# A change to a kernel

A Trainium2 kernel in Tile for eight cores. Each change is traced through the code before it is run; then its result is given, and at the end why.

## The inputs

From the reference program:

~~~python
kernel_name = 'mk_decoder_postln_d1_seqx_r4_0f22d7'
~~~

The reference program's inputs, by name, type and shape, before any split over the cores:

~~~text
x: bfloat16 [4, 512, 512]
ctx_2048: bfloat16 [4, 512, 512]
L0_attn_conv_w: bfloat16 [8192, 1, 4]
L0_attn_w_qkv: bfloat16 [512, 8192]
L0_attn_w_z: bfloat16 [512, 4096]
L0_attn_w_b: bfloat16 [512, 32]
L0_attn_w_a: bfloat16 [512, 32]
L0_attn_w_out: bfloat16 [4096, 512]
L0_attn_dt_bias: bfloat16 [32]
L0_attn_A_log: bfloat16 [32]
L0_attn_norm_w: bfloat16 [128]
L0_xattn_w: bfloat16 [512]
L0_xattn_u: bfloat16 [512]
L0_ffn_A: bfloat16 [64, 16, 512]
L0_ffn_B: bfloat16 [64, 512, 16]
L0_ffn_W: bfloat16 [512, 512]
L0_ffn_bias: bfloat16 [512]
~~~

## The kernel

This version passes the check below. Parts that the changes do not touch are left out, as marked.

~~~python
import numpy as np
import ml_dtypes
import concourse.bass as bass
from concourse import mybir
from concourse.libnrt import (
    PhysicalAddress,
    get_dma_mask_from_physical,
    logical_to_physical_core_id,
)
BF = mybir.dt.bfloat16
F = mybir.dt.float32
ACT = mybir.ActivationFunctionType
OP = mybir.AluOpType
AX = mybir.AxisListType.X
HV, HK = 16, 8
NCH = 4
GCLAMP = -88.0
MASKNEG = -30000.0
PAIRS = ("core_a", "core_b")
def input_shard_spec():
    return {
        "x": (PAIRS, None, None),
# ... lines 23 to 32 left out
def _consts():
    p = np.arange(128)
    ident = np.eye(128, dtype=np.float32)
    l1 = np.zeros((128, 4, 16), np.float32)
    for j in range(4):
        l1[(p // 16) == 2 * j + 1, j, :] = -1.0
    l2 = np.zeros((128, 2, 32), np.float32)
    for j in range(2):
        l2[(p // 32) == 2 * j + 1, j, :] = -1.0
    sel = np.zeros((128, 16), np.float32)
    for q in range(3):
        for h in range(16):
            sel[32 * q + h, h] = 1.0
    cb = np.concatenate([ident, l1.reshape(128, 64), l2.reshape(128, 64), sel], axis=1)
    maske = np.where(p[None, :] >= p[:, None], 0.0, MASKNEG).astype(np.float32)
    cols = np.zeros((128, 8), np.float32)
    cols[:, 0] = 1e-6
    cols[:, 1] = 1e-5
    cols[:, 2] = -0.5
    cols[:, 4:6] = 1.0
    cols[32:48, 4] = -1.0
    cols[:, 3] = 1.0
    eye16 = np.tile(np.eye(16, dtype=np.float32).reshape(1, 256), (128, 1))
    cf = np.concatenate([ident, maske, cols, eye16], axis=1)
    return cb.astype(ml_dtypes.bfloat16), cf
def _bc(ap, shape):
    return ap.to_broadcast(shape)
def kernel(tc, ins, outs):
    nc = tc.nc
    V, S, G, T, SY = nc.vector, nc.scalar, nc.gpsimd, nc.tensor, nc.sync
# ... lines 63 to 67 left out
    scr1 = [nc.dram_tensor(f"scr1{i}", [128, 2, 16, 16], BF) for i in range(2)]
    scrT = [nc.dram_tensor(f"scrT{i}", [128, 2, 16, 16], BF) for i in range(2)]
    scrU = [nc.dram_tensor(f"scrU{i}", [128, 2, 16, 16], BF) for i in range(2)]
    par_sy = SY.partition_id() % 2
    par_v = V.partition_id() % 2
    from contextlib import ExitStack, nullcontext
    es = ExitStack()
    P = es.enter_context(tc.sbuf_pool(name="pers", bufs=1))
    W = es.enter_context(tc.sbuf_pool(name="phW", bufs=3))
    ZS = es.enter_context(tc.sbuf_pool(name="phZ", bufs=2))
    ea = ExitStack()
    A = ea.enter_context(tc.sbuf_pool(name="phA", bufs=1))
    pools = [ea.enter_context(tc.psum_pool(name="psA", bufs=2)), {"mm": 2, "cv": 1, "tr": 2, "lv": 3}]
    def psum(tag, dt=F, shape=(128, 512)):
        return pools[0].tile(list(shape), dt, name=f"ps_{tag}", tag=tag, bufs=pools[1][tag])
    cb = P.tile([128, 128 + 64 + 64 + 16], BF, name="cb")
    cf = P.tile([128, 128 + 128 + 8 + 256], F, name="cf")
    xn = P.tile([128, 4, 512], BF, name="xn")
    xT = P.tile([128, 4, 512], BF, name="xT")
    cwn = A.tile([32, 512], BF, name="cwn")
    xv = x_in[0].rearrange("(t p) d -> p t d", p=128)
    SY.dma_start(out=xn[:, 0:2, :], in_=xv[:, 0:2, :])
    S.dma_start(out=cb[:], in_=cb_d[:, :])
    SY.dma_start(out=xn[:, 2:4, :], in_=xv[:, 2:4, :])
    wab = A.tile([128, 4, 48], BF, name="wab")
    V.memset(wab[:, :, 16:32], 0.0)
    S.dma_start(out=wab[:, :, 0:16], in_=ins["L0_attn_w_a"].rearrange("(k p) n -> p k n", p=128))
    S.dma_start(out=wab[:, :, 32:48], in_=ins["L0_attn_w_b"].rearrange("(k p) n -> p k n", p=128))
    hcol = A.tile([48, 2], BF, name="hcol")
    V.memset(hcol[:], 0.0)
    S.dma_start(out=hcol[0:16, 0:1], in_=ins["L0_attn_dt_bias"].rearrange("(p o) -> p o", o=1))
    S.dma_start(out=hcol[0:16, 1:2], in_=ins["L0_attn_A_log"].rearrange("(p o) -> p o", o=1))
    S.dma_start(out=cf[:], in_=cf_d[:, :])
    ident = cb[:, 0:128]
    m1 = cb[:, 128:192].rearrange("p (b c) -> p b c", b=4)
    m2 = cb[:, 192:256].rearrange("p (b c) -> p b c", b=2)
    sel3 = cb[:, 256:272]
    identf = cf[:, 0:128]
    maske = cf[:, 128:256]
    c_half = cf[:, 258:259]
    eye16 = cf[:, 264:520].rearrange("p (a b) -> p a b", a=16)
    wview = wqkv.rearrange("(k p) n -> p k n", p=128)
    zview = ins["L0_attn_w_z"].rearrange("(k p) n -> p k n", p=128)
    oview = ins["L0_attn_w_out"].rearrange("(h p) n -> p h n", p=128)
    def load_w(view, off):
        w = W.tile([128, 4, 512], BF, name="wch", tag="wch")
        SY.dma_start(out=w[:], in_=view[:, :, bass.ds(off, 512)] if not isinstance(off, int) else view[:, :, off:off + 512])
        return w
    cw = ins["L0_attn_conv_w"]
    wk = [load_w(wview, par_sy * 1024 + 2048)]
    for t0, n, off in ((0, 8, 0), (8, 8, 2048), (16, 16, 4096)):
        SY.dma_start(
            out=cwn[t0:t0 + n, :],
            in_=cw[bass.ds(par_sy * (n * 128) + off, n * 128), 0, :].rearrange("(t p) j -> t (p j)", p=128),
        )
    wk.append(load_w(wview, par_sy * 1024 + (2048 + 512)))
    wq = [load_w(wview, par_sy * 1024 + g * 512) for g in range(2)]
    Kn = P.tile([128, 8, 4, 128], BF, name="Kn")
    Qdec = P.tile([128, 16, 4, 128], BF, name="Qdec")
    AT = P.tile([128, 16, 4, 128], BF, name="AT")
    U = P.tile([128, 16, 4, 128], BF, name="U")
    Vn = P.tile([128, 16, 4, 128], BF, name="Vn")
    M = P.tile([128, 16, 4, 128], BF, name="MW")
    E = A.tile([128, 16, 4, 128], BF, name="E")
    WT = M
    eGc = P.tile([128, 16, 4], F, name="eGc")
    nEG = P.tile([128, 4, 16], F, name="nEG")
    pEG = P.tile([128, 4, 16], F, name="pEG")
    KTc = P.tile([128, 4, 16], F, name="KTc")
    epsq = P.tile([128, 4, 8], F, name="epsq")
    mh = P.tile([128, 16], F, name="mh")
    V.memset(mh[:], -0.5)
    def rsqrt_pool(dst, src, shape):
        mv_ = _bc(mh[:, 0:1], shape) if len(shape) == 2 else _bc(mh[:, 0:1].unsqueeze(2), shape)
        G.tensor_tensor(out=dst, in0=src, in1=mv_, op=OP.pow)
    R2 = ea.enter_context(tc.sbuf_pool(name="phR", bufs=2))
    KT = A.tile([128, 8, 4, 128], BF, name="KT")
    Tm = A.tile([128, 16, 4, 128], BF, name="Tm")
    colH = A.tile([128, 3, 4, 16], F, name="colH")
    wcv = A.tile([128, 4, 32], BF, name="wcv")
    pre = [A.tile([128, 515], BF, name=f"pre{i}") for i in range(3)]
    for t in pre:
        V.memset(t[:, 0:3], 0.0)
    G.memset(U[:], 0.0)
    for k in range(4):
        ps = psum("tr", BF)
# ... lines 154 to 157 left out
    GP = eg.enter_context(tc.sbuf_pool(name="phG", bufs=1))
    hc = GP.tile([48, 4], F, name="hc")
    V.tensor_copy(hc[:, 0:2], hcol[:])
    S.activation(out=hc[0:16, 2:3], in_=hc[0:16, 1:2], func=ACT.Exp)
    V.tensor_scalar(out=hc[0:16, 3:4], in0=hc[0:16, 2:3], scalar1=-1.0, scalar2=None, op0=OP.mult)
    rmask = GP.tile([16, 512], F, name="rmask")
    V.memset(rmask[:], 1.0)
    V.memset(rmask[:, ::128], 0.0)
    G3 = GP.tile([80, 512], BF, name="G3")
    G.memset(G3[:], 0.0)
    ps = psum("mm")
    for k in range(4):
        T.matmul(ps[0:48, :], wab[:, k, :], xT[:, k, :], start=(k == 0), stop=(k == 3))
    sp = GP.tile([48, 512], F, name="sp")
    S.activation(out=sp[:], in_=ps[0:48, :], func=ACT.Softplus, scale=cf[0:48, 260:261], bias=hc[:, 0:1])
    gt = GP.tile([16, 512], F, name="gt")
    V.tensor_scalar(out=gt[:], in0=sp[0:16, :], scalar1=hc[0:16, 3:4], scalar2=GCLAMP, op0=OP.mult, op1=OP.max)
    Gr = GP.tile([16, 512], F, name="Gr")
    V.tensor_tensor_scan(out=Gr[:], data0=rmask[:], data1=gt[:], initial=0.0, op0=OP.mult, op1=OP.add)
    r1 = GP.tile([16, 512], F, name="r1")
    r2 = GP.tile([16, 512], F, name="r2")
    mid = GP.tile([16, 512], BF, name="mid")
    Gc = GP.tile([16, 4, 128], F, name="Gc")
    G4 = Gr[:].rearrange("p (c t) -> p c t", c=4)
    ps = psum("tr")
    V.tensor_copy(G3[0:16, :], Gr[:])
    V.tensor_tensor(out=r1[:], in0=Gr[:], in1=G3[0:16, :], op=OP.subtract)
    V.tensor_copy(mid[:], r1[:])
    V.tensor_copy(G3[32:48, :], mid[:])
    V.tensor_tensor(out=r2[:], in0=r1[:], in1=mid[:], op=OP.subtract)
# ... lines 188 to 190 left out
    psb = psum("lv")
    for c in range(4):
        T.transpose(psb[:, c * 16:16 + c * 16], sp[32:48, c * 128:(c + 1) * 128], identf[32:48, 32:48])
    V.tensor_copy(colH[:, 1, :, :].rearrange("p c h -> p (c h)"), ps[:, 64:128])
    V.tensor_tensor(out=colH[:, 0, :, :].rearrange("p c h -> p (c h)"), in0=psb[:, 0:64],
                    in1=colH[:, 1, :, :].rearrange("p c h -> p (c h)"), op=OP.add)
    npre = [0]
    def diag_of(tile_idx):
        d = R2.tile([128, 4, 128], BF, name="dg", tag="dg", bufs=4)
        G.tensor_tensor(out=d[:], in0=_bc(ident.unsqueeze(1), [128, 4, 128]),
                        in1=_bc(wcv[:, :, tile_idx:tile_idx + 1], [128, 4, 128]), op=OP.mult)
        return d
    def after(ins):
        return tc.issue_after(ins.ins) if ins is not None else nullcontext()
    def proj_conv(w, j, tile_idx, dst, behind=None):
        ps = psum("mm")
        for k in range(4):
            T.matmul(ps[:], w[:, k, j * 128:(j + 1) * 128], xT[:, k, :], start=(k == 0), stop=(k == 3))
        pr = pre[npre[0] % 3]
        (S.copy if npre[0] % 2 else V.tensor_copy)(pr[:, 3:515], ps[:])
        npre[0] += 1
        d = diag_of(tile_idx)
        pc = psum("cv")
        for c in range(4):
            for q in range(4):
                T.matmul(pc[:, c * 128:(c + 1) * 128], pr[:, c * 128 + q:c * 128 + q + 128], d[:, q, :],
                         start=(q == 0), stop=(q == 3))
        with after(behind):
            return S.activation(out=dst, in_=pc[:].rearrange("p (c t) -> p c t", c=4), func=ACT.Silu)
    ps = psum("tr", BF)
    for j in range(4):
        T.transpose(ps[:, j * 32:(j + 1) * 32], cwn[:, j::4], ident[0:32, 0:32])
    V.tensor_copy(wcv[:].rearrange("p j t -> p (j t)"), ps[:, 0:128])
    def sumsq(dst, src, init):
        for c in range(4):
            jk = R2.tile([128, 128], BF, name="jk", tag="jk", bufs=2)
            V.tensor_tensor_reduce(out=jk[:], in0=src[:, c, :], in1=src[:, c, :], scale=1.0, scalar=init,
                                   op0=OP.mult, op1=OP.add, accum_out=dst[:, c:c + 1])
    ssk = A.tile([128, 8, 4], F, name="ssk")
    rsk = A.tile([128, 8, 4], F, name="rsk")
    ssq = A.tile([128, 8, 4], F, name="ssqq")
    for kh in range(8):
        last_silu = proj_conv(wk[kh // 4], kh % 4, 8 + kh, Kn[:, kh, :, :])
        sumsq(ssk[:, kh, :], Kn[:, kh, :, :], 1e-6)
        rsqrt_pool(rsk[:, kh, :], ssk[:, kh, :], [128, 4])
        V.tensor_tensor(out=Kn[:, kh, :, :], in0=Kn[:, kh, :, :],
                        in1=_bc(rsk[:, kh, :].unsqueeze(2), [128, 4, 128]), op=OP.mult)
    G.memset(Tm[:], 0.0)
    last_exp = None
    with after(last_silu):
        S.activation(out=nEG[:], in_=colH[:, 1, :, :], func=ACT.Exp)
    V.tensor_copy(pEG[:], nEG[:])
    V.tensor_scalar(out=nEG[:], in0=nEG[:], scalar1=-1.0, scalar2=None, op0=OP.mult)
    g3c = GP.tile([80, 16, 4], BF, name="g3c")
    V.tensor_tensor(out=g3c[:], in0=_bc(sel3[0:80, :].unsqueeze(2), [80, 16, 4]),
                    in1=_bc(G3[:, 127::128].unsqueeze(1), [80, 16, 4]), op=OP.mult)
    on80 = GP.tile([80, 128], BF, name="on80")
    V.memset(on80[:], 1.0)
    ps = psum("tr")
    T.matmul(ps[:, 0:64], on80[:], g3c[:].rearrange("p h c -> p (h c)"), start=True, stop=True)
    with after(last_silu):
        S.activation(out=eGc[:].rearrange("p h c -> p (h c)"), in_=ps[:, 0:64], func=ACT.Exp)
    L = None
    for kh in range(8):
        for h in (2 * kh, 2 * kh + 1):
            ps = psum("lv")
            T.matmul(ps[:], _bc(sel3[0:80, h:h + 1], [80, 128]), G3[:], start=True, stop=True)
            arg = R2.tile([128, 4, 128], F, name="arg", tag="f2k", bufs=2)
            for c in range(4):
                V.scalar_tensor_tensor(
                    out=arg[:, c, :], in0=ps[:, c * 128:(c + 1) * 128], scalar=colH[:, 0, c, h:h + 1],
                    in1=maske, op0=OP.subtract, op1=OP.min)
            with after(last_silu):
                last_exp = S.activation(out=E[:, h, :, :], in_=arg[:], func=ACT.Exp)
        ps = psum("tr", BF)
        for c in range(4):
            T.transpose(ps[:, c * 128:(c + 1) * 128], Kn[:, kh, c, :], ident)
# ... lines 268 to 272 left out
        V.tensor_tensor(out=M[:, sl, :, :].rearrange("p h c t -> p h (c t)"),
                        in0=_bc(pk[:].unsqueeze(1), [128, 2, 512]),
                        in1=E[:, sl, :, :].rearrange("p h c t -> p h (c t)"), op=OP.mult)
# ... lines 276 to 282 left out
    V.tensor_tensor(out=Gcm[:], in0=_bc(G4[:, :, 127:128], [16, 4, 128]), in1=G4, op=OP.subtract)
    ps = psum("tr")
    for c in range(4):
        T.transpose(ps[:, c * 16:c * 16 + 16], Gcm[:, c, :], identf[0:16, 0:16])
    V.tensor_tensor(out=colH[:, 2, :, :].rearrange("p c h -> p (c h)"), in0=colH[:, 0, :, :].rearrange("p c h -> p (c h)"),
                    in1=colH[:, 1, :, :].rearrange("p c h -> p (c h)"), op=OP.subtract)
    V.tensor_tensor(out=colH[:, 2, :, :].rearrange("p c h -> p (c h)"), in0=ps[:, 0:64],
                    in1=colH[:, 2, :, :].rearrange("p c h -> p (c h)"), op=OP.subtract)
    with after(last_silu):
        last_exp = S.activation(out=KTc[:], in_=colH[:, 2, :, :], func=ACT.Exp)
    eg.close()
    L = ea.enter_context(tc.sbuf_pool(name="phL", bufs=1, reuse_waits="tile"))
    for hf in range(2):
        Mb = L.tile([128, 2, 16, 16], BF, name="Mb", tag="Mb", bufs=2)
        SY.dma_start(out=Mb[:], in_=scr1[hf][:])
        T32 = L.tile([128, 2, 16, 16], F, name="T32", tag="T32", bufs=2)
        tmp = L.tile([128, 2, 16, 16], F, name="tmp", tag="tmp", bufs=1)
# ... lines 300 to 306 left out
        Tb = L.tile([128, 2, 16, 16], BF, name="Tb", tag="Tb", bufs=2)
        Ub = L.tile([128, 2, 16, 16], BF, name="Ub", tag="Ub", bufs=2)
        V.tensor_copy(Tb[:], T32[:])
        V.tensor_copy(Ub[:], T32[:].rearrange("p c i j -> p c j i"))
        SY.dma_start(out=scrT[hf][:], in_=Tb[:])
        SY.dma_start(out=scrU[hf][:], in_=Ub[:])
# ... lines 313 to 317 left out
    for kh in range(8):
        Qn = R2.tile([128, 4, 128], BF, name="Qn", tag="Qn", bufs=2)
        proj_conv(wq[kh // 4], kh % 4, kh, Qn[:], last_exp)
        sumsq(ssq[:, kh, :], Qn[:], 0.0)
        QT = R2.tile([128, 4, 128], BF, name="QT", tag="QT", bufs=2)
        ps = psum("tr", BF)
# ... lines 324 to 330 left out
        V.tensor_tensor(out=AT[:, sl, :, :].rearrange("p h c t -> p h (c t)"),
                        in0=_bc(pq[:].unsqueeze(1), [128, 2, 512]),
                        in1=E[:, sl, :, :].rearrange("p h c t -> p h (c t)"), op=OP.mult)
        for h in (2 * kh, 2 * kh + 1):
            qd = R2.tile([128, 3, 128], BF, name="qd", tag="qd", bufs=2)
            G.tensor_tensor(out=qd[:], in0=Qn[:, 1:4, :], in1=_bc(pEG[:, 1:4, h:h + 1], [128, 3, 128]), op=OP.mult)
            ps = psum("tr", BF)
            for c in range(3):
                T.transpose(ps[:, c * 128:(c + 1) * 128], qd[:, c, :], ident)
            S.copy(Qdec[:, h, 1:4, :], ps[:, 0:384].rearrange("p (c t) -> p c t", c=3))
    V.tensor_scalar(out=epsq[:], in0=ssq[:].rearrange("p k c -> p c k"), scalar1=1.28e-4, scalar2=1.28e-10, op0=OP.mult, op1=OP.add)
    Zb = [[L.tile([128, 8, 128], BF, name=f"z{l}{i}") for i in range(2)] for l in range(3)]
# ... lines 343 to 345 left out
    for g in range(8):
        sl = slice(2 * g, 2 * g + 2)
        Kd = R2.tile([128, 2, 3, 128], BF, name="Kd", tag="Kd", bufs=2)
        G.tensor_tensor(out=Kd[:], in0=_bc(Kn[:, g:g + 1, 1:4, :], [128, 2, 3, 128]),
                        in1=_bc(nEG[:, 1:4, sl].rearrange("p c h -> p h c").unsqueeze(3), [128, 2, 3, 128]), op=OP.mult)
# ... lines 351 to 353 left out
        for l, b in ((0, 16), (1, 32), (2, 64)):
            nb = 64 // b
            Z = Zb[l][g % 2]
# ... lines 357 to 386 left out
        for r in range(2):
            h = 2 * g + r
            pw = psum("tr")
            for c in range(1, 4):
                T.matmul(pw[:, (c - 1) * 128:c * 128], Kd[:, r, c - 1, :], U[:, h, c, :], start=True, stop=True)
            S.copy(WT[:, h, 1:4, :], pw[:, 0:384].rearrange("p (c t) -> p c t", c=3))
    for g in range(4):
        w = load_w(wview, par_sy * 2048 + (4096 + g * 512))
        for j in range(4):
            h = g * 4 + j
            proj_conv(w, j, 16 + h, Vn[:, h, :, :], last_exp)
    def z_chunk(c):
        zs = ZS.tile([128, 16, 128], BF, name="zs", tag="zs")
        for g in range(4):
            w = load_w(zview, g * 512)
            ps = psum("mm")
            for k in range(4):
                T.matmul(ps[:], xT[:, k, c * 128:(c + 1) * 128], w[:, k, :], start=(k == 0), stop=(k == 3))
            S.activation(out=zs[:, g * 4:(g + 1) * 4, :], in_=ps[:].rearrange("p (h d) -> p h d", h=4), func=ACT.Silu)
        return zs
    with after(last_exp):
        zsc = z_chunk(0)
    ea.close()
    with ExitStack() as eb:
        pools[:] = [eb.enter_context(tc.psum_pool(name="psB", bufs=2)), {"mm": 2, "cv": 2, "tr": 2, "lv": 2}]
        B1 = eb.enter_context(tc.sbuf_pool(name="phB", bufs=1, reuse_waits="tile"))
        B2 = eb.enter_context(tc.sbuf_pool(name="phB2", bufs=2, reuse_waits="tile"))
        nw = B1.tile([128, 1], BF, name="nw")
        SY.dma_start(out=nw[:], in_=ins["L0_attn_norm_w"].rearrange("(p o) -> p o", o=1))
        nwf = B1.tile([128, 1], F, name="nwf")
        V.tensor_copy(nwf[:], nw[:])
        uwn = B1.tile([128, 2, 2], BF, name="uwn")
        SY.dma_start(out=uwn[:, 0, :], in_=ins["L0_xattn_w"].rearrange("(i p) -> p i", p=128))
        SY.dma_start(out=uwn[:, 1, :], in_=ins["L0_xattn_u"].rearrange("(i p) -> p i", p=128))
        uw = B1.tile([128, 2, 2], F, name="uw")
        V.tensor_copy(uw[:], uwn[:])
        cx = B2.tile([128, 4, 256], BF, name="cx", tag="stage")
        SY.dma_start(out=cx[:], in_=ins["ctx_2048"][0].rearrange("(t p) d -> p t d", p=128))
        vT = B1.tile([128, 2, 512], BF, name="vT")
        bias = B1.tile([1, 512], BF, name="bias")
        SY.dma_start(out=bias[:], in_=ins["L0_ffn_bias"].rearrange("(o j) -> o j", o=1))
        ones = B1.tile([1, 128], BF, name="ones")
        V.memset(ones[:], 1.0)
        aT = B1.tile([128, 4, 1024], BF, name="aT")
        Bt = B1.tile([128, 8, 512], BF, name="Bt")
        wT = B1.tile([128, 4, 512], BF, name="wT")
        def vT_prep():
            for i in range(2):
                ps = psum("tr", BF)
                for t in range(4):
                    T.transpose(ps[:, t * 128:(t + 1) * 128], cx[:, t, i * 128:(i + 1) * 128], ident)
                V.tensor_copy(vT[:, i, :], ps[:])
        def ffn_prep():
            aview = ins["L0_ffn_A"].rearrange("a r h -> (a r) h").rearrange("(k p) h -> p k h", p=128)
            bview = ins["L0_ffn_B"].rearrange("a (q p) r -> q p a r", p=128)
            for half in range(2):
                An = B2.tile([128, 4, 512], BF, name="An", tag="stage")
                SY.dma_start(out=An[:], in_=aview[:, half * 4:half * 4 + 4, :])
                for k in range(4):
                    ps = psum("tr", BF)
                    for q in range(4):
                        T.transpose(ps[:, q * 128:(q + 1) * 128], An[:, q, k * 128:(k + 1) * 128], ident)
                    (S.copy if half else V.tensor_copy)(aT[:, k, half * 512:(half + 1) * 512], ps[:])
            for half in range(2):
                Bn = B2.tile([128, 2, 64, 16], BF, name="Bn", tag="stage")
                for q in range(2):
                    SY.dma_start(out=Bn[:, q, :, :], in_=bview[half * 2 + q])
                for q in range(2):
                    for kg in range(2):
                        ps = psum("tr", BF)
                        for k in range(4):
                            T.transpose(ps[:, k * 128:(k + 1) * 128],
                                        Bn[:, q, (kg * 4 + k) * 8:(kg * 4 + k + 1) * 8, :].rearrange("p a r -> p (a r)"), ident)
                        o = (half * 2 + q) * 128
                        (S.copy if kg else V.tensor_copy)(Bt[:, kg * 4:kg * 4 + 4, o:o + 128], ps[:].rearrange("p (k t) -> p k t", k=4))
            Wn = B2.tile([128, 4, 512], BF, name="Wn", tag="stage")
            SY.dma_start(out=Wn[:], in_=ins["L0_ffn_W"].rearrange("(k p) h -> p k h", p=128))
            for k in range(4):
                ps = psum("tr", BF)
                for q in range(4):
                    T.transpose(ps[:, q * 128:(q + 1) * 128], Wn[:, q, k * 128:(k + 1) * 128], ident)
                (S.copy if k % 2 else V.tensor_copy)(wT[:, k, :], ps[:])
        recv = [B1.tile([128, 512], BF, name=f"recv{c}") for c in range(4)]
        part = [B2.tile([128, 512], BF, name=f"part{c}", tag="part", bufs=1) for c in range(4)]
        sx = [B1.tile([128, 2, 2, 256], F, name=f"sx{g}") for g in range(2)]
        sown = [B1.tile([128, 2, 256], F, name=f"sown{g}") for g in range(2)]
        fin = [nc.dram_tensor(f"fin{g}", [8, 128, 512], BF) for g in range(2)]
        fo = [B1.tile([128, 512], BF, name=f"fo{g}") for g in range(2)]
        stq = [None]
        St1 = B1.tile([128, 16, 128], BF, name="St1")
        opq = {}
        def scan_buf(nm, c, init):
            if c == 0:
                opq[nm] = B1.tile([128, 2, 129], F, name=nm)
                V.memset(opq[nm][:, :, 0:1], init)
            else:
                V.tensor_copy(opq[nm][:, :, 0:1], opq[nm][:, :, 128:129])
            return opq[nm]
        cc = eb.enter_context(tc.collective(
            replica_groups=[list(range(8))],
            shared_outs=[t[:] for t in (*recv, *sx, *fin)], sems=8))
        def peer_send(dst, src, sem, slot=None, self_too=False):
            n = None
            for arm in tc.SwitchCoreId([mybir.EngineType.Pool], n=512):
# ... lines 491 to 503 left out
        def layernorm_stats(src):
            st = B2.tile([128, 6], F, name="bst")
            V.bn_stats(st[:], src)
            mv = B2.tile([128, 2], F, name="mv")
            V.bn_aggr(mv[:], st[:])
            rstd = B2.tile([128, 1], F, name="rstd")
            V.tensor_scalar(out=rstd[:], in0=mv[:, 1:2], scalar1=1e-5, scalar2=None, op0=OP.add)
            rsqrt_pool(rstd[:], rstd[:], [128, 1])
            return mv, rstd
        def delta_chunk(c, zs):
            onT = B2.tile([128, 16, 128], BF, name="onT", bufs=1)
            ssq = B2.tile([128, 16], F, name="ssq")
            rr = B2.tile([128, 16], F, name="rr")
# ... lines 517 to 520 left out
            for q in range(4):
                hs = slice(4 * q, 4 * q + 4)
                ks = slice(2 * q, 2 * q + 2)
                if c < 3:
                    Kt = B2.tile([128, 4, 128], BF, name="Kt")
# ... lines 526 to 529 left out
                    if c > 0:
                        Sd = B2.tile([128, 4, 128], BF, name="Sd")
# ... lines 532 to 534 left out
                for i in range(4):
                    h = 4 * q + i
                    T.matmul(pd[:, i * 128:(i + 1) * 128], U[:, h, c, :], Vn[:, h, c, :], start=True, stop=(c == 0))
                    if c > 0:
                        T.matmul(pd[:, i * 128:(i + 1) * 128], WT[:, h, c, :], So[:, h, :], start=False, stop=True)
                D = Vn[:, hs, c, :]
                S.copy(D, pd[:].rearrange("p (h d) -> p h d", h=4))
                if c < 3:
                    pst = psum("lv")
                    if c > 0:
                        T.matmul(pst[:], ident, Sd[:].rearrange("p h d -> p (h d)"), start=True, stop=False)
                    for i in range(4):
                        T.matmul(pst[:, i * 128:(i + 1) * 128], Kt[:, i, :], D[:, i, :], start=(c == 0), stop=(c == 0 or i == 3))
                    S.copy(Sn[:, hs, :], pst[:].rearrange("p (h d) -> p h d", h=4))
                po = psum("cv")
                for i in range(4):
# ... lines 551 to 557 left out
                for i in range(4):
                    h = 4 * q + i
                    jk = B2.tile([128, 128], BF, name=f"jk{q % 2}", tag=f"jk{q % 2}")
# ... lines 561 to 571 left out
                for i in range(4):
                    T.transpose(pt[:, i * 128:(i + 1) * 128], og[:, i, :], ident)
                S.activation(out=onT[:, hs, :], in_=pt[:].rearrange("p (h d) -> p h d", h=4), func=ACT.Copy, scale=nwf[:])
            pw = psum("mm")
            for q in range(4):
# ... lines 577 to 582 left out
            x0 = B2.tile([128, 512], F, name="x0")
# ... lines 584 to 586 left out
        def wkv_chunk(c, x0):
            x1 = x0
            V.tensor_tensor(out=x1[:], in0=x0[:], in1=recv[c][:], op=OP.add)
            mv, rstd = layernorm_stats(x1[:])
            k1 = B2.tile([128, 256], F, name="k1", bufs=1)
            V.tensor_scalar(out=k1[:], in0=x1[:, bass.ds(par_v * 256, 256)], scalar1=mv[:, 0:1], scalar2=rstd[:],
                            op0=OP.subtract, op1=OP.mult)
            ps = psum("tr")
            for i in range(2):
                T.transpose(ps[:, i * 128:(i + 1) * 128], k1[:, i * 128:(i + 1) * 128], identf)
            kT = B2.tile([128, 2, 128], F, name="kT", bufs=1)
            S.copy(kT[:], ps[:, 0:256].rearrange("p (i t) -> p i t", i=2))
            Ob, Pb, Qb = scan_buf("Ob", c, -1e38), scan_buf("Pb", c, 0.0), scan_buf("Qb", c, 0.0)
            t0 = 0
            for i in range(2):
                V.tensor_tensor_scan(out=Ob[:, i, t0 + 1:t0 + 129], data0=_bc(uw[:, 0, i:i + 1], [128, 128]), data1=kT[:, i, :],
                                     initial=Ob[:, i, t0:t0 + 1], op0=OP.add, op1=OP.max)
            op = Ob[:, :, t0:t0 + 128]
            oc = Ob[:, :, t0 + 1:t0 + 129]
            xx = B2.tile([128, 4, 2, 128], F, name="xx", tag="stage")
            no = B2.tile([128, 2, 128], F, name="no", bufs=1)
            for i in range(2):
                V.scalar_tensor_tensor(out=no[:, i, :], in0=kT[:, i, :], scalar=uw[:, 1, i:i + 1], in1=op[:, i, :], op0=OP.add, op1=OP.max)
                V.scalar_tensor_tensor(out=xx[:, 0, i, :], in0=op[:, i, :], scalar=uw[:, 0, i:i + 1], in1=oc[:, i, :], op0=OP.add, op1=OP.subtract)
                V.scalar_tensor_tensor(out=xx[:, 3, i, :], in0=kT[:, i, :], scalar=uw[:, 1, i:i + 1], in1=no[:, i, :], op0=OP.add, op1=OP.subtract)
            G.tensor_tensor(out=xx[:, 1, :, :], in0=kT[:], in1=oc, op=OP.subtract)
            G.tensor_tensor(out=xx[:, 2, :, :], in0=op, in1=no[:], op=OP.subtract)
            ex = xx
            S.activation(out=ex[:], in_=xx[:], func=ACT.Exp)
            vv = vT[:, :, c * 128:c * 128 + 128]
            ev = B2.tile([128, 2, 128], F, name="ev", bufs=1)
            V.tensor_tensor(out=ev[:], in0=ex[:, 1, :, :], in1=vv, op=OP.mult)
            for i in range(2):
                V.tensor_tensor_scan(out=Pb[:, i, t0 + 1:t0 + 129], data0=ex[:, 0, i, :], data1=ev[:, i, :],
                                     initial=Pb[:, i, t0:t0 + 1], op0=OP.mult, op1=OP.add)
                V.tensor_tensor_scan(out=Qb[:, i, t0 + 1:t0 + 129], data0=ex[:, 0, i, :], data1=ex[:, 1, i, :],
                                     initial=Qb[:, i, t0:t0 + 1], op0=OP.mult, op1=OP.add)
            pp_ = Pb[:, :, t0:t0 + 128]
            qp_ = Qb[:, :, t0:t0 + 128]
            nu = B2.tile([128, 2, 128], F, name="nu", tag="no", bufs=1)
            de = B2.tile([128, 2, 128], F, name="de", bufs=1)
            e2 = B2.tile([128, 2, 128], F, name="e2", tag="k1", bufs=1)
            G.tensor_tensor(out=e2[:], in0=ex[:, 3, :, :], in1=vv, op=OP.mult)
            V.tensor_tensor(out=de[:], in0=ex[:, 2, :, :], in1=qp_, op=OP.mult)
            V.tensor_tensor(out=de[:], in0=de[:], in1=ex[:, 3, :, :], op=OP.add)
            V.reciprocal(de[:], de[:])
            V.tensor_tensor(out=nu[:], in0=ex[:, 2, :, :], in1=pp_, op=OP.mult)
            V.tensor_tensor(out=nu[:], in0=nu[:], in1=e2[:], op=OP.add)
            V.tensor_tensor(out=nu[:], in0=nu[:], in1=de[:], op=OP.mult)
            V.tensor_tensor(out=sown[c // 2][:, :, (c % 2) * 128:(c % 2) * 128 + 128], in0=nu[:], in1=kT[:], op=OP.add)
        def ffn(g):
            n = peer_send(sx[g][:], sown[g][:], cc.sems[4 + g], slot=lambda d, r: d[:, r, :, :], self_too=True)
            cc.wait_inc(cc.sems[4 + g], n, acquire=[sx[g][:]])
            se = B2.tile([128, 4, 128], F, name="se", tag="stage")
# ... lines 641 to 645 left out
            x2 = B2.tile([128, 512], F, name="x2", bufs=1)
            V.tensor_scalar(out=x2[:], in0=ps[:], scalar1=mv[:, 0:1], scalar2=rstd[:], op0=OP.subtract, op1=OP.mult)
            xh = B2.tile([128, 2, 512], BF, name="xh", bufs=1)
            S.copy(xh[:, 0, :], x2[:])
            V.tensor_tensor(out=xh[:, 1, :], in0=x2[:], in1=xh[:, 0, :], op=OP.subtract)
            x2T = B2.tile([128, 2, 4, 128], BF, name="x2T", bufs=1)
# ... lines 652 to 657 left out
            vsq = B2.tile([128, 64, 16], F, name="vsq", tag="stage")
            for half in range(2):
                for i in range(2):
                    for k in range(4):
                        T.matmul(pv[half][:], x2T[:, i, k, :], aT[:, k, half * 512:(half + 1) * 512],
                                 start=(i == 0 and k == 0), stop=(i == 1 and k == 3))
                S.activation(out=vsq[:, half * 32:(half + 1) * 32, :], in_=pv[half][:].rearrange("p (a r) -> p a r", r=16), func=ACT.Square)
            pb = psum("mm")
            for k in range(4):
                T.matmul(pb[:], x2T[:, 0, k, :], wT[:, k, :], start=(k == 0), stop=False)
            T.matmul(pb[:], ones[:], bias[:], start=False, stop=False)
            arr = B2.tile([128, 64], F, name="arr", bufs=1)
            V.tensor_reduce(out=arr[:], in_=vsq[:], axis=AX, op=OP.add)
            top = B2.tile([128, 8], F, name="top", bufs=1)
            V.max(top[:], arr[:])
            ro = B2.tile([128, 64], F, name="ro", bufs=1)
# ... lines 674 to 679 left out
            vr = B2.tile([128, 16], F, name="vr", bufs=1)
            V.tensor_reduce(out=vr[:], in_=rv[:].rearrange("p a r -> p r a"), axis=AX, op=OP.add)
            ov = B2.tile([128, 64, 16], BF, name="ov", tag="xh", bufs=1)
            V.tensor_tensor(out=ov[:], in0=_bc(ro[:].unsqueeze(2), [128, 64, 16]), in1=_bc(vr[:].unsqueeze(1), [128, 64, 16]), op=OP.mult)
            ovT = B2.tile([128, 8, 128], BF, name="ovT", tag="x2T", bufs=1)
# ... lines 685 to 692 left out
            x3 = B2.tile([128, 512], F, name="x3", tag="x0")
# ... lines 694 to 702 left out
        x0 = delta_chunk(0, zsc)
        zsc = z_chunk(1)
        wkv_chunk(0, x0)
        x0 = delta_chunk(1, zsc)
        zsc = z_chunk(2)
        ffn_prep()
        wkv_chunk(1, x0)
        x0 = delta_chunk(2, zsc)
        zsc = z_chunk(3)
        ffn(0)
        wkv_chunk(2, x0)
        x0 = delta_chunk(3, zsc)
        wkv_chunk(3, x0)
        ffn(1)
    es.close()
~~~

## The check

Each version is built for the chip and then run in the instruction-level simulator with its race detector on. The run must end, and the outputs must be finite and agree with the reference within bounds. A version can fail by a data race, a semaphore race, a deadlock, NaN or inf, wrong values, a read of memory that it has not written, or a refusal by the build. The simulator fills memory that was never written with NaN and refuses most reads of bytes that still belong to an earlier tile. Tile gives a tile its slot at its first write; tiles of one tag take their slots in the order in which the code first writes them, while other ready work may be reordered; a deadlock over slots is found when the kernel is built.

## Change 1, to the kernel above

~~~diff
--- before.py
+++ after.py
@@ -43,8 +43,8 @@
     for q in range(3):
         for h in range(16):
             sel[32 * q + h, h] = 1.0
-    cb = np.concatenate([ident, l1.reshape(128, 64), l2.reshape(128, 64), sel], axis=1)
     maske = np.where(p[None, :] >= p[:, None], 0.0, MASKNEG).astype(np.float32)
+    cb = np.concatenate([ident, l1.reshape(128, 64), l2.reshape(128, 64), sel, maske], axis=1)
     cols = np.zeros((128, 8), np.float32)
     cols[:, 0] = 1e-6
     cols[:, 1] = 1e-5
@@ -53,7 +53,7 @@
     cols[32:48, 4] = -1.0
     cols[:, 3] = 1.0
     eye16 = np.tile(np.eye(16, dtype=np.float32).reshape(1, 256), (128, 1))
-    cf = np.concatenate([ident, maske, cols, eye16], axis=1)
+    cf = np.concatenate([ident, cols, eye16], axis=1)
     return cb.astype(ml_dtypes.bfloat16), cf
 def _bc(ap, shape):
     return ap.to_broadcast(shape)
@@ -74,21 +74,26 @@
     es = ExitStack()
     P = es.enter_context(tc.sbuf_pool(name="pers", bufs=1))
     W = es.enter_context(tc.sbuf_pool(name="phW", bufs=3))
-    ZS = es.enter_context(tc.sbuf_pool(name="phZ", bufs=2))
     ea = ExitStack()
     A = ea.enter_context(tc.sbuf_pool(name="phA", bufs=1))
     pools = [ea.enter_context(tc.psum_pool(name="psA", bufs=2)), {"mm": 2, "cv": 1, "tr": 2, "lv": 3}]
     def psum(tag, dt=F, shape=(128, 512)):
         return pools[0].tile(list(shape), dt, name=f"ps_{tag}", tag=tag, bufs=pools[1][tag])
-    cb = P.tile([128, 128 + 64 + 64 + 16], BF, name="cb")
-    cf = P.tile([128, 128 + 128 + 8 + 256], F, name="cf")
+    cb = P.tile([128, 128 + 64 + 64 + 16 + 128], BF, name="cb")
+    cf = P.tile([128, 128 + 8 + 256], F, name="cf")
     xn = P.tile([128, 4, 512], BF, name="xn")
     xT = P.tile([128, 4, 512], BF, name="xT")
     cwn = A.tile([32, 512], BF, name="cwn")
+    cw = ins["L0_attn_conv_w"]
     xv = x_in[0].rearrange("(t p) d -> p t d", p=128)
     SY.dma_start(out=xn[:, 0:2, :], in_=xv[:, 0:2, :])
     S.dma_start(out=cb[:], in_=cb_d[:, :])
     SY.dma_start(out=xn[:, 2:4, :], in_=xv[:, 2:4, :])
+    for t0, n, off in ((0, 8, 0), (8, 8, 2048), (16, 16, 4096)):
+        SY.dma_start(
+            out=cwn[t0:t0 + n, :],
+            in_=cw[bass.ds(par_sy * (n * 128) + off, n * 128), 0, :].rearrange("(t p) j -> t (p j)", p=128),
+        )
     wab = A.tile([128, 4, 48], BF, name="wab")
     V.memset(wab[:, :, 16:32], 0.0)
     S.dma_start(out=wab[:, :, 0:16], in_=ins["L0_attn_w_a"].rearrange("(k p) n -> p k n", p=128))
@@ -103,9 +108,8 @@
     m2 = cb[:, 192:256].rearrange("p (b c) -> p b c", b=2)
     sel3 = cb[:, 256:272]
     identf = cf[:, 0:128]
-    maske = cf[:, 128:256]
-    c_half = cf[:, 258:259]
-    eye16 = cf[:, 264:520].rearrange("p (a b) -> p a b", a=16)
+    maskb = cb[:, 272:400]
+    eye16 = cf[:, 136:392].rearrange("p (a b) -> p a b", a=16)
     wview = wqkv.rearrange("(k p) n -> p k n", p=128)
     zview = ins["L0_attn_w_z"].rearrange("(k p) n -> p k n", p=128)
     oview = ins["L0_attn_w_out"].rearrange("(h p) n -> p h n", p=128)
@@ -113,20 +117,18 @@
         w = W.tile([128, 4, 512], BF, name="wch", tag="wch")
         SY.dma_start(out=w[:], in_=view[:, :, bass.ds(off, 512)] if not isinstance(off, int) else view[:, :, off:off + 512])
         return w
-    cw = ins["L0_attn_conv_w"]
     wk = [load_w(wview, par_sy * 1024 + 2048)]
-    for t0, n, off in ((0, 8, 0), (8, 8, 2048), (16, 16, 4096)):
-        SY.dma_start(
-            out=cwn[t0:t0 + n, :],
-            in_=cw[bass.ds(par_sy * (n * 128) + off, n * 128), 0, :].rearrange("(t p) j -> t (p j)", p=128),
-        )
     wk.append(load_w(wview, par_sy * 1024 + (2048 + 512)))
     wq = [load_w(wview, par_sy * 1024 + g * 512) for g in range(2)]
     Kn = P.tile([128, 8, 4, 128], BF, name="Kn")
     Qdec = P.tile([128, 16, 4, 128], BF, name="Qdec")
     AT = P.tile([128, 16, 4, 128], BF, name="AT")
     U = P.tile([128, 16, 4, 128], BF, name="U")
-    Vn = P.tile([128, 16, 4, 128], BF, name="Vn")
+    dgV = P.tile([128, 16, 4, 128], BF, name="dgV")
+    preV = P.tile([128, 4, 4, 131], BF, name="preV")
+    vs = [P.tile([128, 16, 128], BF, name="vs0"), None]
+    zsb = [P.tile([128, 16, 128], BF, name="zs0"), None]
+    G.memset(preV[:, :, :, 0:3], 0.0)
     M = P.tile([128, 16, 4, 128], BF, name="MW")
     E = A.tile([128, 16, 4, 128], BF, name="E")
     WT = M
@@ -134,6 +136,7 @@
     nEG = P.tile([128, 4, 16], F, name="nEG")
     pEG = P.tile([128, 4, 16], F, name="pEG")
     KTc = P.tile([128, 4, 16], F, name="KTc")
+    Vn = None
     epsq = P.tile([128, 4, 8], F, name="epsq")
     mh = P.tile([128, 16], F, name="mh")
     V.memset(mh[:], -0.5)
@@ -148,7 +151,16 @@
     pre = [A.tile([128, 515], BF, name=f"pre{i}") for i in range(3)]
     for t in pre:
         V.memset(t[:, 0:3], 0.0)
-    G.memset(U[:], 0.0)
+    ps = psum("tr", BF)
+    for j in range(4):
+        T.transpose(ps[:, j * 32:(j + 1) * 32], cwn[:, j::4], ident[0:32, 0:32])
+    V.tensor_copy(wcv[:].rearrange("p j t -> p (j t)"), ps[:, 0:128])
+    dgK = [R2.tile([128, 4, 128], BF, name="dgk", tag="dg", bufs=8) for _ in range(8)]
+    def build_diag(eng, d, tile_idx):
+        eng.tensor_tensor(out=d, in0=_bc(ident.unsqueeze(1), [128, 4, 128]),
+                          in1=_bc(wcv[:, :, tile_idx:tile_idx + 1], [128, 4, 128]), op=OP.mult)
+    for kh in range(8):
+        build_diag(V if kh % 2 else G, dgK[kh][:], 8 + kh)
     for k in range(4):
         ps = psum("tr", BF)
         for t in range(4):
@@ -169,7 +181,7 @@
     for k in range(4):
         T.matmul(ps[0:48, :], wab[:, k, :], xT[:, k, :], start=(k == 0), stop=(k == 3))
     sp = GP.tile([48, 512], F, name="sp")
-    S.activation(out=sp[:], in_=ps[0:48, :], func=ACT.Softplus, scale=cf[0:48, 260:261], bias=hc[:, 0:1])
+    S.activation(out=sp[:], in_=ps[0:48, :], func=ACT.Softplus, scale=cf[0:48, 132:133], bias=hc[:, 0:1])
     gt = GP.tile([16, 512], F, name="gt")
     V.tensor_scalar(out=gt[:], in0=sp[0:16, :], scalar1=hc[0:16, 3:4], scalar2=GCLAMP, op0=OP.mult, op1=OP.max)
     Gr = GP.tile([16, 512], F, name="Gr")
@@ -192,24 +204,18 @@
     for c in range(4):
         T.transpose(psb[:, c * 16:16 + c * 16], sp[32:48, c * 128:(c + 1) * 128], identf[32:48, 32:48])
     V.tensor_copy(colH[:, 1, :, :].rearrange("p c h -> p (c h)"), ps[:, 64:128])
-    V.tensor_tensor(out=colH[:, 0, :, :].rearrange("p c h -> p (c h)"), in0=psb[:, 0:64],
-                    in1=colH[:, 1, :, :].rearrange("p c h -> p (c h)"), op=OP.add)
+    V.scalar_tensor_tensor(out=colH[:, 0, :, :].rearrange("p c h -> p (c h)"), in0=psb[:, 0:64], scalar=-1.0,
+                           in1=colH[:, 1, :, :].rearrange("p c h -> p (c h)"), op0=OP.mult, op1=OP.subtract)
     npre = [0]
-    def diag_of(tile_idx):
-        d = R2.tile([128, 4, 128], BF, name="dg", tag="dg", bufs=4)
-        G.tensor_tensor(out=d[:], in0=_bc(ident.unsqueeze(1), [128, 4, 128]),
-                        in1=_bc(wcv[:, :, tile_idx:tile_idx + 1], [128, 4, 128]), op=OP.mult)
-        return d
     def after(ins):
         return tc.issue_after(ins.ins) if ins is not None else nullcontext()
-    def proj_conv(w, j, tile_idx, dst, behind=None):
+    def proj_conv(w, j, d, dst, behind=None):
         ps = psum("mm")
         for k in range(4):
             T.matmul(ps[:], w[:, k, j * 128:(j + 1) * 128], xT[:, k, :], start=(k == 0), stop=(k == 3))
         pr = pre[npre[0] % 3]
         (S.copy if npre[0] % 2 else V.tensor_copy)(pr[:, 3:515], ps[:])
         npre[0] += 1
-        d = diag_of(tile_idx)
         pc = psum("cv")
         for c in range(4):
             for q in range(4):
@@ -217,10 +223,6 @@
                          start=(q == 0), stop=(q == 3))
         with after(behind):
             return S.activation(out=dst, in_=pc[:].rearrange("p (c t) -> p c t", c=4), func=ACT.Silu)
-    ps = psum("tr", BF)
-    for j in range(4):
-        T.transpose(ps[:, j * 32:(j + 1) * 32], cwn[:, j::4], ident[0:32, 0:32])
-    V.tensor_copy(wcv[:].rearrange("p j t -> p (j t)"), ps[:, 0:128])
     def sumsq(dst, src, init):
         for c in range(4):
             jk = R2.tile([128, 128], BF, name="jk", tag="jk", bufs=2)
@@ -230,11 +232,12 @@
     rsk = A.tile([128, 8, 4], F, name="rsk")
     ssq = A.tile([128, 8, 4], F, name="ssqq")
     for kh in range(8):
-        last_silu = proj_conv(wk[kh // 4], kh % 4, 8 + kh, Kn[:, kh, :, :])
+        last_silu = proj_conv(wk[kh // 4], kh % 4, dgK[kh], Kn[:, kh, :, :])
         sumsq(ssk[:, kh, :], Kn[:, kh, :, :], 1e-6)
         rsqrt_pool(rsk[:, kh, :], ssk[:, kh, :], [128, 4])
         V.tensor_tensor(out=Kn[:, kh, :, :], in0=Kn[:, kh, :, :],
                         in1=_bc(rsk[:, kh, :].unsqueeze(2), [128, 4, 128]), op=OP.mult)
+    G.memset(U[:], 0.0)
     G.memset(Tm[:], 0.0)
     last_exp = None
     with after(last_silu):
@@ -254,14 +257,12 @@
     for kh in range(8):
         for h in (2 * kh, 2 * kh + 1):
             ps = psum("lv")
-            T.matmul(ps[:], _bc(sel3[0:80, h:h + 1], [80, 128]), G3[:], start=True, stop=True)
-            arg = R2.tile([128, 4, 128], F, name="arg", tag="f2k", bufs=2)
-            for c in range(4):
-                V.scalar_tensor_tensor(
-                    out=arg[:, c, :], in0=ps[:, c * 128:(c + 1) * 128], scalar=colH[:, 0, c, h:h + 1],
-                    in1=maske, op0=OP.subtract, op1=OP.min)
+            T.matmul(ps[:], _bc(sel3[0:80, h:h + 1], [80, 128]), G3[:], start=True, stop=False)
+            T.matmul(ps[:], ident, _bc(maskb.unsqueeze(1), [128, 4, 128]), start=False, stop=True)
             with after(last_silu):
-                last_exp = S.activation(out=E[:, h, :, :], in_=arg[:], func=ACT.Exp)
+                for c in range(4):
+                    last_exp = S.activation(out=E[:, h, c, :], in_=ps[:, c * 128:(c + 1) * 128], func=ACT.Exp,
+                                            bias=colH[:, 0, c, h:h + 1])
         ps = psum("tr", BF)
         for c in range(4):
             T.transpose(ps[:, c * 128:(c + 1) * 128], Kn[:, kh, c, :], ident)
@@ -285,9 +286,9 @@
     for c in range(4):
         T.transpose(ps[:, c * 16:c * 16 + 16], Gcm[:, c, :], identf[0:16, 0:16])
     V.tensor_tensor(out=colH[:, 2, :, :].rearrange("p c h -> p (c h)"), in0=colH[:, 0, :, :].rearrange("p c h -> p (c h)"),
-                    in1=colH[:, 1, :, :].rearrange("p c h -> p (c h)"), op=OP.subtract)
+                    in1=colH[:, 1, :, :].rearrange("p c h -> p (c h)"), op=OP.add)
     V.tensor_tensor(out=colH[:, 2, :, :].rearrange("p c h -> p (c h)"), in0=ps[:, 0:64],
-                    in1=colH[:, 2, :, :].rearrange("p c h -> p (c h)"), op=OP.subtract)
+                    in1=colH[:, 2, :, :].rearrange("p c h -> p (c h)"), op=OP.add)
     with after(last_silu):
         last_exp = S.activation(out=KTc[:], in_=colH[:, 2, :, :], func=ACT.Exp)
     eg.close()
@@ -317,7 +318,9 @@
                 SY.dma_start(out=full[b, 8 * hf:8 * hf + 8, :, b].rearrange("p h c t -> p (h c) t"), in_=dv[k])
     for kh in range(8):
         Qn = R2.tile([128, 4, 128], BF, name="Qn", tag="Qn", bufs=2)
-        proj_conv(wq[kh // 4], kh % 4, kh, Qn[:], last_exp)
+        dq = R2.tile([128, 4, 128], BF, name="dgq", tag="dg", bufs=8)
+        build_diag(G, dq[:], kh)
+        proj_conv(wq[kh // 4], kh % 4, dq, Qn[:], last_exp)
         sumsq(ssq[:, kh, :], Qn[:], 0.0)
         QT = R2.tile([128, 4, 128], BF, name="QT", tag="QT", bufs=2)
         ps = psum("tr", BF)
@@ -333,7 +336,7 @@
                         in1=E[:, sl, :, :].rearrange("p h c t -> p h (c t)"), op=OP.mult)
         for h in (2 * kh, 2 * kh + 1):
             qd = R2.tile([128, 3, 128], BF, name="qd", tag="qd", bufs=2)
-            G.tensor_tensor(out=qd[:], in0=Qn[:, 1:4, :], in1=_bc(pEG[:, 1:4, h:h + 1], [128, 3, 128]), op=OP.mult)
+            (V if h % 2 else G).tensor_tensor(out=qd[:], in0=Qn[:, 1:4, :], in1=_bc(pEG[:, 1:4, h:h + 1], [128, 3, 128]), op=OP.mult)
             ps = psum("tr", BF)
             for c in range(3):
                 T.transpose(ps[:, c * 128:(c + 1) * 128], qd[:, c, :], ident)
@@ -390,13 +393,31 @@
             for c in range(1, 4):
                 T.matmul(pw[:, (c - 1) * 128:c * 128], Kd[:, r, c - 1, :], U[:, h, c, :], start=True, stop=True)
             S.copy(WT[:, h, 1:4, :], pw[:, 0:384].rearrange("p (c t) -> p c t", c=3))
-    for g in range(4):
-        w = load_w(wview, par_sy * 2048 + (4096 + g * 512))
-        for j in range(4):
-            h = g * 4 + j
-            proj_conv(w, j, 16 + h, Vn[:, h, :, :], last_exp)
+    for h in range(16):
+        build_diag(G, dgV[:, h, :, :], 16 + h)
+    def v_chunk(c, behind=None):
+        vt = vs[c % 2]
+        for g in range(4):
+            w = load_w(wview, par_sy * 2048 + (4096 + g * 512))
+            ps = psum("mm")
+            for j in range(4):
+                for k in range(4):
+                    T.matmul(ps[:, j * 128:(j + 1) * 128], w[:, k, j * 128:(j + 1) * 128],
+                             xT[:, k, c * 128:(c + 1) * 128], start=(k == 0), stop=(k == 3))
+            pv = preV[:, g, :, :]
+            if c:
+                V.tensor_copy(pv[:, :, 0:3], pv[:, :, 128:131])
+            (S.copy if g % 2 else V.tensor_copy)(pv[:, :, 3:131], ps[:].rearrange("p (j t) -> p j t", j=4))
+            pc = psum("cv")
+            for j in range(4):
+                for q in range(4):
+                    T.matmul(pc[:, j * 128:(j + 1) * 128], pv[:, j, q:q + 128], dgV[:, 4 * g + j, q, :],
+                             start=(q == 0), stop=(q == 3))
+            with after(behind):
+                S.activation(out=vt[:, 4 * g:4 * g + 4, :], in_=pc[:].rearrange("p (j t) -> p j t", j=4), func=ACT.Silu)
+        return vt
     def z_chunk(c):
-        zs = ZS.tile([128, 16, 128], BF, name="zs", tag="zs")
+        zs = zsb[c % 2]
         for g in range(4):
             w = load_w(zview, g * 512)
             ps = psum("mm")
@@ -404,11 +425,12 @@
                 T.matmul(ps[:], xT[:, k, c * 128:(c + 1) * 128], w[:, k, :], start=(k == 0), stop=(k == 3))
             S.activation(out=zs[:, g * 4:(g + 1) * 4, :], in_=ps[:].rearrange("p (h d) -> p h d", h=4), func=ACT.Silu)
         return zs
+    vsc = v_chunk(0, last_exp)
     with after(last_exp):
         zsc = z_chunk(0)
     ea.close()
     with ExitStack() as eb:
-        pools[:] = [eb.enter_context(tc.psum_pool(name="psB", bufs=2)), {"mm": 2, "cv": 2, "tr": 2, "lv": 2}]
+        pools[:] = [eb.enter_context(tc.psum_pool(name="psB", bufs=2)), {"mm": 2, "cv": 1, "ac": 2, "tr": 1, "lv": 2}]
         B1 = eb.enter_context(tc.sbuf_pool(name="phB", bufs=1, reuse_waits="tile"))
         B2 = eb.enter_context(tc.sbuf_pool(name="phB2", bufs=2, reuse_waits="tile"))
         nw = B1.tile([128, 1], BF, name="nw")
@@ -473,7 +495,10 @@
         fin = [nc.dram_tensor(f"fin{g}", [8, 128, 512], BF) for g in range(2)]
         fo = [B1.tile([128, 512], BF, name=f"fo{g}") for g in range(2)]
         stq = [None]
-        St1 = B1.tile([128, 16, 128], BF, name="St1")
+        St1 = U[:, :, 0, :]
+        onT = Qdec[:, :, 0, :]
+        vs[1] = B1.tile([128, 16, 128], BF, name="vs1")
+        zsb[1] = B1.tile([128, 16, 128], BF, name="zs1")
         opq = {}
         def scan_buf(nm, c, init):
             if c == 0:
@@ -510,8 +535,7 @@
             V.tensor_scalar(out=rstd[:], in0=mv[:, 1:2], scalar1=1e-5, scalar2=None, op0=OP.add)
             rsqrt_pool(rstd[:], rstd[:], [128, 1])
             return mv, rstd
-        def delta_chunk(c, zs):
-            onT = B2.tile([128, 16, 128], BF, name="onT", bufs=1)
+        def delta_chunk(c, zs, vt):
             ssq = B2.tile([128, 16], F, name="ssq")
             rr = B2.tile([128, 16], F, name="rr")
             So = stq[0]
@@ -534,10 +558,10 @@
                 pd = psum("lv")
                 for i in range(4):
                     h = 4 * q + i
-                    T.matmul(pd[:, i * 128:(i + 1) * 128], U[:, h, c, :], Vn[:, h, c, :], start=True, stop=(c == 0))
+                    T.matmul(pd[:, i * 128:(i + 1) * 128], U[:, h, c, :], vt[:, h, :], start=True, stop=(c == 0))
                     if c > 0:
                         T.matmul(pd[:, i * 128:(i + 1) * 128], WT[:, h, c, :], So[:, h, :], start=False, stop=True)
-                D = Vn[:, hs, c, :]
+                D = vt[:, hs, :]
                 S.copy(D, pd[:].rearrange("p (h d) -> p h d", h=4))
                 if c < 3:
                     pst = psum("lv")
@@ -546,7 +570,7 @@
                     for i in range(4):
                         T.matmul(pst[:, i * 128:(i + 1) * 128], Kt[:, i, :], D[:, i, :], start=(c == 0), stop=(c == 0 or i == 3))
                     S.copy(Sn[:, hs, :], pst[:].rearrange("p (h d) -> p h d", h=4))
-                po = psum("cv")
+                po = psum("ac")
                 for i in range(4):
                     h = 4 * q + i
                     o = po[:, i * 128:(i + 1) * 128]
@@ -572,7 +596,7 @@
                 for i in range(4):
                     T.transpose(pt[:, i * 128:(i + 1) * 128], og[:, i, :], ident)
                 S.activation(out=onT[:, hs, :], in_=pt[:].rearrange("p (h d) -> p h d", h=4), func=ACT.Copy, scale=nwf[:])
-            pw = psum("mm")
+            pw = psum("ac")
             for q in range(4):
                 wo = load_w(oview[:, 4 * q:4 * q + 4, :], 0)
                 for i in range(4):
@@ -662,7 +686,7 @@
                         T.matmul(pv[half][:], x2T[:, i, k, :], aT[:, k, half * 512:(half + 1) * 512],
                                  start=(i == 0 and k == 0), stop=(i == 1 and k == 3))
                 S.activation(out=vsq[:, half * 32:(half + 1) * 32, :], in_=pv[half][:].rearrange("p (a r) -> p a r", r=16), func=ACT.Square)
-            pb = psum("mm")
+            pb = psum("ac")
             for k in range(4):
                 T.matmul(pb[:], x2T[:, 0, k, :], wT[:, k, :], start=(k == 0), stop=False)
             T.matmul(pb[:], ones[:], bias[:], start=False, stop=False)
@@ -700,18 +724,18 @@
                 ov_ = outs[0].rearrange("b (g r p) d -> g r p b d", g=2, r=2)[g, r]
                 (SY if r else S).dma_start(out=ov_, in_=fin[g][:].rearrange("(b r) p d -> r p b d", r=2)[r])
         vT_prep()
-        x0 = delta_chunk(0, zsc)
-        zsc = z_chunk(1)
+        x0 = delta_chunk(0, zsc, vsc)
+        vsc, zsc = v_chunk(1), z_chunk(1)
         wkv_chunk(0, x0)
-        x0 = delta_chunk(1, zsc)
-        zsc = z_chunk(2)
+        x0 = delta_chunk(1, zsc, vsc)
+        vsc, zsc = v_chunk(2), z_chunk(2)
         ffn_prep()
         wkv_chunk(1, x0)
-        x0 = delta_chunk(2, zsc)
-        zsc = z_chunk(3)
+        x0 = delta_chunk(2, zsc, vsc)
+        vsc, zsc = v_chunk(3), z_chunk(3)
         ffn(0)
         wkv_chunk(2, x0)
-        x0 = delta_chunk(3, zsc)
+        x0 = delta_chunk(3, zsc, vsc)
         wkv_chunk(3, x0)
         ffn(1)
     es.close()
~~~

### Trace

1. The diff, in order.
   - `_consts`: the mask moves from `cf` to bf16 `cb` columns 272:400; `cf` shrinks to 392 columns.
   - Pools: `ZS` goes. `cwn` loads move earlier. `cf` offsets become 132 and 136:392.
   - `Vn` is replaced by `dgV`, `preV`, `vs0`, `zs0`.
   - K diagonals are built early in tag `dg`, bufs 4 to 8; the `wcv` transpose moves up. `G.memset(U)` moves down.
   - `colH[:,0]` changes sign. The mask is added by a matmul, and `arg` goes.
   - Q diagonals use `dg`; half of the `qd` products move to V.
   - `v_chunk` replaces the whole-sequence V projection.
   - psB tags become mm 2, cv 1, ac 2, tr 1, lv 2.
   - `St1` and `onT` become slices of `U` and `Qdec`; `vs1` and `zs1` go in `B1`.
   - `delta_chunk` takes `vt`, and the calls are rewired.

2. Constants. `cf` is ident 0:128, cols 128:136, eye16 136:392. Old scale column 260 was cols index 4; new column 132 is index 4 too. `cb` is 272+128=400 wide, matching its tile. These agree.

3. Sign and mask. New `colH[:,0]` is psb·(-1) − colH1, the old value negated. Its use as `bias` gives ps − old, as before. In `colH[:,2]`, colH0 + colH1 = −psb, and adding ps gives ps − psb, the former result. `ident.T @ maskb` adds mask[p,t] in each of the four chunks. The first matmul has `start=True` over 128 partitions and 512 columns, and the second accumulates.

4. Can the lost `min` overflow Exp? With 127 steps of at least -88, a masked difference is at most about 11176, and the mask is about -30000, so Exp sees under -18000 and gives 0. On the unmasked side G falls with t and the softplus term is subtracted, so the argument stays non-positive up to rounding. Finite, same values.

5. Diagonals. `wcv` is written by V.tensor_copy from the transposed `cwn` before `build_diag` reads it; `cwn` is loaded by the three earlier DMAs and `ident` by the `cb` DMA. dgK[0..7] fill eight slots. The ninth, `dq` for kh=0, takes dgK[0]'s slot after its last matmul in the K loop, which precedes it in code. kh=7 takes dgK[7]'s. No cycle.

6. `v_chunk`. For c=0, columns 0:3 come from `G.memset(preV[:, :, :, 0:3], 0.0)` and 3:131 from the copy. For c=1, columns 128:131 (tokens 125..127) move to 0:3 before the new tokens overwrite them; c=3 is alike. Tap q reads q:q+128, ending at 131. Four groups share a bank, each finished before the next `start`; the Trainium skill's PSUM page says `first_mm` clears bits and not data, so finished columns survive.

7. Buffers by parity. vs0 serves chunks 0 and 2, vs1 chunks 1 and 3. `v_chunk(2)` follows `delta_chunk(1)` in code, after chunk 0's reads, which Tile tracks. `vs[1]` and `zsb[1]` are bound before `v_chunk(1)`.

8. Is a live slice overwritten through the aliases? `Qdec` is written only at 1:4, so slice 0 is free for `onT`. `U[:, h, 0, :]` is read by chunk 0's `pd` for heads hs; `Sn[:, hs]` is written later in that same q from a result that depends on `pd`. Which buffer `Sn` names per chunk lies in left-out lines. The printed order is harmless either way.

9. PSUM: 2+1+2+1+2=8 banks. For `pv`, half 0 is written and read by Square before half 1 is first written; the tag line is left out. `pb` and `pw` in `ac` have two slots. No printed cycle.

10. Space at the phase A peak, bytes per partition. P:
   - cb 800, cf 1568, xn 4096, xT 4096, Kn 8192;
   - Qdec, AT, U, dgV, M at 16384 each = 81920;
   - preV 4192, vs0 4096, zs0 4096;
   - small columns 1216.

   Sum 114272. W: 3·4096=12288.

   A: cwn 1024, wab 384, hcol 8, E 16384, KT 8192, Tm 16384, colH 768, wcv 256, pre 3090, ssk/rsk/ssq 384; sum about 46870.

   R2: dg 8192, jk 512, Qn 2048, QT 2048, qd 1536, Kd 3072; sum 17408. Running total about 190838.

11. L opens after GP closes, while P, W, A and R2 are open: Mb 2048, T32 4096, tmp 2048, Tb 2048, Ub 2048, Zb 6·2048=12288; sum 24576. Total about 215414.
   The Trainium skill's SBUF page gives about 208 KiB usable. The sum is about 2,600 over before padding.

12. Does the same sum admit the earlier version? There `Vn` 16384, two `zs` 8192 and 512 more bytes of `cf` stand against dgV, preV, vs0, zs0 and 256 bytes of `cb`: 3936 less. dg was 4096 with `arg` 4096, the same as dg 8192 now. That gives 211478, under the limit by 1514. The count is consistent with a version that builds, and the growth of 3936 exceeds that slack. Tiles in left-out lines can only raise both totals.

13. Phase B moves alike: `St1` and `onT` leave (8192), `vs1` and `zs1` arrive (8192), so the P growth of 3936 remains. Printed tiles there came to roughly 207000 before; it is tight too.

14. Weighing. Arithmetic, ordering, conv carry and aliases close. The open fault is room: phase A's pools held together need 215414 bytes against about 212,800. That would be met at the build, before any run. The doubt is whether the allocator keeps exactly these tags together and reserves the full scratch. The forecast is a refusal for lack of SBUF. Were it to pass, the riskiest access would be `St1` over `U[:, :, 0, :]`, closed by `pd` reading those heads first.

Verdict before the run: the build refuses it (chance of passing: 40 in 100).

### Result

The version was refused by the build.

~~~text
ValueError: Not enough space for pool "phL" with 24 kb per partition, max_allocated=0 in MemoryType.SB. There was 21.375 kb per partition left
Pool allocated at kernel.py:336
~~~

## Trying a fix

Steps 11 to 13 found it: `phL` needs 24 kb, the message leaves 21.375, so 2688 bytes are missing, and phase B carries the same 3936 growth. One rotating `preV` with a halo saves 3040 in both; `eye16` in phase A's pool saves phase B another 1024.

~~~diff
--- before.py
+++ after.py
@@ -81,5 +81,6 @@
         return pools[0].tile(list(shape), dt, name=f"ps_{tag}", tag=tag, bufs=pools[1][tag])
     cb = P.tile([128, 128 + 64 + 64 + 16 + 128], BF, name="cb")
-    cf = P.tile([128, 128 + 8 + 256], F, name="cf")
+    cf = P.tile([128, 128 + 8], F, name="cf")
+    eyet = A.tile([128, 256], F, name="eyet")
     xn = P.tile([128, 4, 512], BF, name="xn")
     xT = P.tile([128, 4, 512], BF, name="xT")
@@ -103,5 +104,6 @@
     S.dma_start(out=hcol[0:16, 0:1], in_=ins["L0_attn_dt_bias"].rearrange("(p o) -> p o", o=1))
     S.dma_start(out=hcol[0:16, 1:2], in_=ins["L0_attn_A_log"].rearrange("(p o) -> p o", o=1))
-    S.dma_start(out=cf[:], in_=cf_d[:, :])
+    S.dma_start(out=cf[:], in_=cf_d[:, 0:136])
+    S.dma_start(out=eyet[:], in_=cf_d[:, 136:392])
     ident = cb[:, 0:128]
     m1 = cb[:, 128:192].rearrange("p (b c) -> p b c", b=4)
@@ -110,5 +112,5 @@
     identf = cf[:, 0:128]
     maskb = cb[:, 272:400]
-    eye16 = cf[:, 136:392].rearrange("p (a b) -> p a b", a=16)
+    eye16 = eyet[:].rearrange("p (a b) -> p a b", a=16)
     wview = wqkv.rearrange("(k p) n -> p k n", p=128)
     zview = ins["L0_attn_w_z"].rearrange("(k p) n -> p k n", p=128)
@@ -126,8 +128,9 @@
     U = P.tile([128, 16, 4, 128], BF, name="U")
     dgV = P.tile([128, 16, 4, 128], BF, name="dgV")
-    preV = P.tile([128, 4, 4, 131], BF, name="preV")
+    preV = P.tile([128, 4, 131], BF, name="preV")
+    haloV = P.tile([128, 4, 4, 3], BF, name="haloV")
     vs = [P.tile([128, 16, 128], BF, name="vs0"), None]
     zsb = [P.tile([128, 16, 128], BF, name="zs0"), None]
-    G.memset(preV[:, :, :, 0:3], 0.0)
+    G.memset(haloV[:], 0.0)
     M = P.tile([128, 16, 4, 128], BF, name="MW")
     E = A.tile([128, 16, 4, 128], BF, name="E")
@@ -405,8 +408,9 @@
                     T.matmul(ps[:, j * 128:(j + 1) * 128], w[:, k, j * 128:(j + 1) * 128],
                              xT[:, k, c * 128:(c + 1) * 128], start=(k == 0), stop=(k == 3))
-            pv = preV[:, g, :, :]
-            if c:
-                V.tensor_copy(pv[:, :, 0:3], pv[:, :, 128:131])
+            pv = preV
+            V.tensor_copy(pv[:, :, 0:3], haloV[:, g, :, :])
             (S.copy if g % 2 else V.tensor_copy)(pv[:, :, 3:131], ps[:].rearrange("p (j t) -> p j t", j=4))
+            if c < 3:
+                V.tensor_copy(haloV[:, g, :, :], pv[:, :, 128:131])
             pc = psum("cv")
             for j in range(4):
~~~

`phL` then has 21.375 plus 2.969 kb, above 24. Phase B's total falls 128 bytes below the version that passed. The halo carries the same three tokens per head, and Tile orders the reuse of `preV`. Remaining risks are a left-out phase B use of `eye16`, which is unlikely, and a value or ordering fault in the aliases `St1` and `onT` that the refusal hid. Passing is the more likely outcome. Chance of passing: 77 in 100.

The patched version passed the check.

The build now places `phL` and the check passes, which confirms the shortage; nothing was run on a chip. The patch cures it and gives up an overlap: each group's writes to the one `preV` wait for the previous group's convolution matmuls. "One rotating `preV`" is loose for one buffer. Moving `eye16` leaned on left-out lines, and no run tested that hunk alone or showed that phase B needed it.

## Why change 1 failed

The deciding rule is that a pool must fit, when it opens, beside every pool still held. L opens after `eg.close()`, but P, W, A and R2 stay open until later. Before the change the same pools and `ZS` left 25824 bytes, 1248 more than L asks for, and that margin protected these lines; `dg` at eight slots cost 4096, which the removed `arg` returned.

On a chip. The build refuses this version, so no program exists and nothing reaches a chip.

The trace in hindsight. Steps 10 and 11 decided it: the pools and their order were right. The message prints no limit, but the trace's about 212,800 fits its figures to within roughly 100 bytes. The pools below L come to about 190,840 as printed, and with the 21888 left that makes about 212,700 against about 212,800, so roughly 100 bytes of padding were uncounted; step 11 says "before padding".

Step 12 is false in "under the limit by 1514": the message's figure gives 21888 + 3936 - 24576 = 1248. Its growth of 3936 recounts correctly. Step 14 is short in "need 215414 bytes": with the uncounted padding the need is about 215,500, which is 2688 over.

The doubt in step 14, whether exactly these tags are held together and the full scratch is reserved, is settled to within those roughly 100 bytes. Steps 8 and 9 leaned on left-out lines for `Sn` and the `pv` tag. Phase B of step 13 fits in the patched version, which keeps `vs1` and `zs1` but holds 4064 bytes less in P (3040 and 1024), so that run does not show whether phase B would have fitted with the growth.

To carry over. When a change adds, enlarges or moves long-lived SBUF tiles, add up in bytes every pool still open at the next pool's opening, and compare the net growth with the earlier version's spare room.
